# Starting credits for the semaphores that hand buffers back between engines, with every wait on them raised by one

A Trainium2 kernel in raw Bass, reviewed for correctness before it was run.

## The reference

~~~python
import numpy as np
import jax
import jax.numpy as jnp
def _softmax(x, axis=-1):
    return jax.nn.softmax(x, axis=axis)
def _gelu(x):
    return jax.nn.gelu(x, approximate=True)
def _silu(x):
    return jax.nn.silu(x)
def _sigmoid(x):
    return jax.nn.sigmoid(x)
def _layernorm(x, axis=-1, eps=1e-05):
    m = jnp.mean(x, axis=axis, keepdims=True)
    v = jnp.var(x, axis=axis, keepdims=True)
    return (x - m) / jnp.sqrt(v + eps)
def _scatter_add(tgt, idx, src, axis=0):
    return tgt.at[idx].add(src)
def _segment_sum(src, seg, n):
    return jax.ops.segment_sum(src, seg, n)
kernel_name = 'mk_gnn_resnorm_d1_gnn_r8_a9337d'
def setup_inputs(seed: int=0):
    np.random.seed(seed)
    _w = jnp.asarray
    def _rec_inputs():
        import jax
        import jax.numpy as jnp
        _gk = jax.random.key(seed)
        x = -0.000202 + 1 * jax.random.normal(jax.random.fold_in(_gk, 1), (12500, 64), jnp.float32)
        _s = jax.random.randint(jax.random.fold_in(_gk, 2), (100000,), 0, 12500, jnp.int32)
        _d = jax.random.randint(jax.random.fold_in(_gk, 3), (100000,), 0, 12500, jnp.int32)
        _loop = jnp.arange(12500, dtype=jnp.int32)
        src = jnp.concatenate([_s, _d, _loop])
        dst = jnp.concatenate([_d, _s, _loop])
        _o = jnp.argsort(dst, stable=True)
        src = src[_o]
        dst = dst[_o]
        edge_attr_16 = -5.3897e-05 + 0.999841 * jax.random.normal(jax.random.fold_in(_gk, 11), (212500, 16), jnp.float32)
        return (x, src, dst, edge_attr_16)
    x, src, dst, edge_attr_16 = _rec_inputs()
    def _L0_gnn_setup():
        import jax, jax.numpy as jnp
        import numpy as np
        N, E, D, ED, H, O = (12500, 200000, 64, 16, 64, 64)
        key = jax.random.key(seed)
        ks = jax.random.split(key, 8)
        fan_in = 2 * D + ED
        s = 1.0 / np.sqrt(fan_in)
        return {'x': jax.random.normal(ks[0], (N, D), dtype=jnp.float32), 'edge_attr': jax.random.normal(ks[1], (E, ED), dtype=jnp.float32), 'edge_index': jax.random.randint(ks[2], (2, E), 0, N, dtype=jnp.int32), 'W1': jax.random.normal(ks[3], (fan_in, H), dtype=jnp.float32) * s, 'b1': jnp.zeros((H,), dtype=jnp.float32), 'W2': jax.random.normal(ks[4], (2 * H + ED, H), dtype=jnp.float32) * s, 'b2': jnp.zeros((H,), dtype=jnp.float32), 'W3': jax.random.normal(ks[5], (2 * H + ED, O), dtype=jnp.float32) * s, 'b3': jnp.zeros((O,), dtype=jnp.float32)}
    _L0_gnn_all = _L0_gnn_setup()
    _L0_gnn_in = {k: v for k, v in _L0_gnn_all.items() if k in ('W1', 'b1', 'W2', 'b2', 'W3', 'b3')}
    del _L0_gnn_all
    return {'x': x, 'src': src, 'dst': dst, 'edge_attr_16': edge_attr_16, 'L0_gnn_W1': _L0_gnn_in['W1'], 'L0_gnn_b1': _L0_gnn_in['b1'], 'L0_gnn_W2': _L0_gnn_in['W2'], 'L0_gnn_b2': _L0_gnn_in['b2'], 'L0_gnn_W3': _L0_gnn_in['W3'], 'L0_gnn_b3': _L0_gnn_in['b3']}
def reference(x, src, dst, edge_attr_16, L0_gnn_W1, L0_gnn_b1, L0_gnn_W2, L0_gnn_b2, L0_gnn_W3, L0_gnn_b3):
    import jax
    import jax.numpy as jnp
    def _L0_gnn_ref(x, edge_attr, edge_index, W1, b1, W2, b2, W3, b3):
        import jax, jax.numpy as jnp
        import numpy as np
        N, E, D, ED, H, O = (12500, 200000, 64, 16, 64, 64)
        src = edge_index[0]
        dst = edge_index[1]
        n_nodes = x.shape[0]
        def conv(h, W, b):
            m = jnp.concatenate([h[dst], h[src], edge_attr], axis=1) @ W + b
            return jax.ops.segment_sum(m, dst, num_segments=n_nodes)
        h = jax.nn.relu(conv(x, W1, b1))
        h = jax.nn.relu(conv(h, W2, b2))
        return conv(h, W3, b3)
    edge_index = jnp.stack([src, dst])
    x = _layernorm(x + _L0_gnn_ref(x, edge_attr_16, edge_index, L0_gnn_W1, L0_gnn_b1, L0_gnn_W2, L0_gnn_b2, L0_gnn_W3, L0_gnn_b3), axis=-1)
    return x
_drawn_inputs = setup_inputs
def setup_inputs(seed=0):
    import zlib
    import numpy as np
    out = dict(_drawn_inputs(seed))
    spreads = {'L0_gnn_b1': (0.0, 0.1), 'L0_gnn_b2': (0.0, 0.577), 'L0_gnn_b3': (0.0, 0.8)}
    factors = {}
    for name, (base, spread) in spreads.items():
        noise = np.random.default_rng([zlib.crc32(name.encode()), seed]).standard_normal(out[name].shape)
        drawn = base * np.exp(spread * noise) if base else spread * noise
        out[name] = jnp.asarray(drawn.astype(out[name].dtype))
    for name, factor in factors.items():
        out[name] = (out[name] * factor).astype(out[name].dtype)
    return out
~~~

## The kernel before

This version passed the check below.

~~~python
import concourse.bass as bass
from concourse import mybir
from contextlib import ExitStack
def gnn_kernel(nc, x, src, dst, edge_attr, weights, out):
    fp32 = mybir.dt.float32
    i32 = mybir.dt.int32
    ALU = mybir.AluOpType
    ACT = mybir.ActivationFunctionType
    X = mybir.AxisListType.X
    N, D = x.shape
    E, ED = edge_attr.shape
    P = nc.NUM_PARTITIONS
    LAYERS = len(weights)
    TILES = -(-N // P)
    NP = TILES * P
    NODE_REST = N - (TILES - 1) * P
    J = 16
    GROUP = P * J
    GROUPS = -(-E // GROUP)
    RING = 4
    ROUNDS = GROUPS // RING
    assert GROUPS == ROUNDS * RING and GROUPS <= P
    REST = E - (GROUPS - 1) * GROUP
    REST_P, REST_J = divmod(REST, J)
    S = D + ED + 1
    BT = 7
    B = BT * P
    BATCHES = TILES // BT
    assert BATCHES * BT == TILES
    BANK = 512
    CUTS = [(0, BANK), (BANK, B)]
    SHIFT = P.bit_length() - 1
    EPS = 1e-5
    DMA = 16
    feats = [x] + [nc.dram_tensor(f"feats_{n}", (NP, D), fp32).ap() for n in range(1, LAYERS)]
    src_groups = src[0:(GROUPS - 1) * GROUP].rearrange("(g p j) -> p g j", p=P, j=J)
    dst_groups = dst[0:(GROUPS - 1) * GROUP].rearrange("(g p j) -> p g j", p=P, j=J)
    attr_groups = edge_attr[0:(GROUPS - 1) * GROUP, :].rearrange("(g p j) c -> g p (j c)", p=P, j=J)
    ctx = ExitStack()
    with ctx:
        def sb(name, shape, dt=fp32):
            return ctx.enter_context(nc.sbuf_tensor(name, shape, dt))
        def pb(name, shape):
            return ctx.enter_context(nc.psum_tensor(name, shape, fp32))
        def sem(name):
            return ctx.enter_context(nc.semaphore(name))
        sums = sb("sums", [S, NP])
        own = sb("own", [S, NP])
        rows = sb("rows", [P, RING, J, S])
        masks = sb("masks", [P, 2, J, P])
        src_all = sb("src_all", [P, GROUPS, J], i32)
        dst_all = sb("dst_all", [P, GROUPS, J], i32)
        dst_f = sb("dst_f", [P, GROUPS, J])
        src_stage = sb("src_stage", [P, RING, J], i32)
        attr_stage = sb("attr_stage", [P, RING, J * ED])
        ident = sb("ident", [P, P])
        iota_sb = sb("iota_sb", [P, P])
        tile_base = sb("tile_base", [P, TILES])
        ends = sb("ends", [P, 2, GROUPS])
        group_ends = sb("group_ends", [P, 2])
        tile_span = sb("tile_span", [1, GROUPS, 2], i32)
        span_nodes = sb("span_nodes", [1, GROUPS, 2], i32)
        w_own = [sb(f"w_own{n}", [S, D]) for n in range(LAYERS)]
        w_sum = [sb(f"w_sum{n}", [S, D]) for n in range(LAYERS)]
        pick_deg = sb("pick_deg", [S, D])
        act_t = sb("act_t", [D, B])
        node_rows = sb("node_rows", [P, 2, BT, D])
        x_rows = sb("x_rows", [P, 2, BT, D])
        sq = sb("sq", [P, BT, D])
        mean = sb("mean", [P, BT])
        var = sb("var", [P, BT])
        std = sb("std", [P, BT])
        rstd = sb("rstd", [P, BT])
        eps = sb("eps", [P, 1])
        zeros = sb("zeros", [D, 1])
        part = pb("part", [P, 2, BANK])
        deg_ps = pb("deg_ps", [P, 2 * BANK])
        conv_ps = pb("conv_ps", [P, 2 * BANK])
        turn_ps = pb("turn_ps", [P, BANK])
        iota_ps = pb("iota_ps", [P, BANK])
        iota = iota_ps[:, 0:P]
        turned = turn_ps[:, 0:BT * D].rearrange("p (t d) -> p t d", d=D)
        def per_node(v):
            return v[:, :].rearrange("p (t a) -> p t a", a=1).to_broadcast([P, BT, D])
        consts_ready = sem("consts_ready")
        zeros_ready = sem("zeros_ready")
        lists_cleared = sem("lists_cleared")
        src_loaded = sem("src_loaded")
        dst_loaded = sem("dst_loaded")
        w_loaded = sem("w_loaded")
        x_loaded = [sem(f"x_loaded{b}") for b in range(2)]
        x_turned = sem("x_turned")
        x_kept = sem("x_kept")
        ends_ready = sem("ends_ready")
        ends_turned = sem("ends_turned")
        group_ends_ready = sem("group_ends_ready")
        group_ends_turned = sem("group_ends_turned")
        span_ready = sem("span_ready")
        src_staged = [sem(f"src_staged{s}") for s in range(RING)]
        rows_landed = [sem(f"rows_landed{s}") for s in range(RING)]
        rows_used = [sem(f"rows_used{s}") for s in range(RING)]
        attr_landed = [sem(f"attr_landed{s}") for s in range(RING)]
        attr_copied = [sem(f"attr_copied{s}") for s in range(RING)]
        masks_ready = sem("masks_ready")
        part_ready = sem("part_ready")
        part_taken = sem("part_taken")
        layer_summed = sem("layer_summed")
        deg_ready = sem("deg_ready")
        own_scaled = sem("own_scaled")
        conv_ready = sem("conv_ready")
        act_ready = sem("act_ready")
        own_kept = sem("own_kept")
        sums_cleared = sem("sums_cleared")
        act_turned = sem("act_turned")
        nodes_ready = sem("nodes_ready")
        nodes_stored = [sem(f"nodes_stored{b}") for b in range(2)]
        dve_step = sem("dve_step")
        norm_step = sem("norm_step")
        var_ready = sem("var_ready")
        std_ready = sem("std_ready")
        block = ctx.enter_context(nc.Block())
        @block.sync
        def _(sp):
            sp.wait_ge(lists_cleared, 2)
            last = GROUPS - 1
            for edges, groups, held, loaded in ((src, src_groups, src_all, src_loaded),
                                                (dst, dst_groups, dst_all, dst_loaded)):
                sp.dma_start(held[:, 0:last, :], groups).then_inc(loaded, DMA)
                tail = edges[last * GROUP:last * GROUP + REST_P * J].rearrange("(p j) -> p j", j=J)
                sp.dma_start(held[0:REST_P, last, :], tail).then_inc(loaded, DMA)
                tail = edges[E - REST_J:E].rearrange("(p j) -> p j", p=1)
                sp.dma_start(held[REST_P:REST_P + 1, last, 0:REST_J], tail).then_inc(loaded, DMA)
            for n, (w, b) in enumerate(weights):
                sp.dma_start(w_own[n][0:D, :], w[0:D, :]).then_inc(w_loaded, DMA)
                sp.dma_start(w_sum[n][0:D + ED, :], w[D:2 * D + ED, :]).then_inc(w_loaded, DMA)
                sp.dma_start(w_sum[n][D + ED:S, :], b.rearrange("(a d) -> a d", a=1)).then_inc(w_loaded, DMA)
            def load_x(batch, slot, partial):
                at = batch * B
                count = NODE_REST if partial else P
                sp.dma_start(x_rows[:, slot, 0:BT - 1, :],
                             x[bass.ds(at, (BT - 1) * P), :].rearrange("(t p) d -> p t d", p=P)
                             ).then_inc(x_loaded[slot], DMA)
                sp.dma_start(x_rows[0:count, slot, BT - 1, :],
                             x[bass.ds(at + (BT - 1) * P, count), :]).then_inc(x_loaded[slot], DMA)
            for s in range(RING):
                sp.dma_start(attr_stage[:, s, :], attr_groups[s, :, :]).then_inc(attr_landed[s], DMA)
            for slot in range(2):
                load_x(slot, slot, False)
            with sp.Fori(1, BATCHES // 2 - 1) as i:
                for slot in range(2):
                    sp.wait_ge(x_turned, 2 * i + slot - 1)
                    load_x(2 * i + slot, slot, False)
            for batch in (BATCHES - 2, BATCHES - 1):
                sp.wait_ge(x_turned, batch - 1)
                load_x(batch, batch % 2, batch == BATCHES - 1)
            with sp.Fori(1, ROUNDS - 1) as i:
                for s in range(RING):
                    sp.wait_ge(attr_copied[s], i)
                    sp.dma_start(attr_stage[:, s, :], attr_groups[i * RING + s, :, :]).then_inc(attr_landed[s], DMA)
            for s in range(RING):
                g = (ROUNDS - 1) * RING + s
                sp.wait_ge(attr_copied[s], ROUNDS - 1)
                if g < last:
                    sp.dma_start(attr_stage[:, s, :], attr_groups[g, :, :]).then_inc(attr_landed[s], DMA)
                else:
                    sp.dma_start(attr_stage[0:REST_P, s, :],
                                 edge_attr[last * GROUP:last * GROUP + REST_P * J, :]
                                 .rearrange("(p j) c -> p (j c)", j=J)).then_inc(attr_landed[s], DMA)
                    sp.dma_start(attr_stage[REST_P:REST_P + 1, s, 0:REST_J * ED],
                                 edge_attr[E - REST_J:E, :].rearrange("(p j) c -> p (j c)", p=1)
                                 ).then_inc(attr_landed[s], DMA)
            for layer in range(LAYERS - 1):
                done = layer * BATCHES
                table = feats[layer + 1].rearrange("(b t p) d -> b p t d", p=P, t=BT)
                with sp.Fori(0, BATCHES // 2) as i:
                    for slot in range(2):
                        sp.wait_ge(nodes_ready, done + 2 * i + slot + 1)
                        sp.dma_start(table[2 * i + slot, :, :, :], node_rows[:, slot, :, :]).then_inc(nodes_stored[slot], DMA)
            done = (LAYERS - 1) * BATCHES
            def store(batch, slot, partial):
                count = NODE_REST if partial else P
                sp.dma_start(out[bass.ds(batch * B, (BT - 1) * P), :].rearrange("(t p) d -> p t d", p=P),
                             node_rows[:, slot, 0:BT - 1, :]).then_inc(nodes_stored[slot], DMA)
                sp.dma_start(out[bass.ds(batch * B + (BT - 1) * P, count), :],
                             node_rows[0:count, slot, BT - 1, :]).then_inc(nodes_stored[slot], DMA)
            for slot in range(2):
                load_x(slot, slot, False)
            with sp.Fori(0, BATCHES // 2 - 2) as i:
                for slot in range(2):
                    sp.wait_ge(nodes_ready, done + 2 * i + slot + 1)
                    store(2 * i + slot, slot, False)
                    load_x(2 * i + slot + 2, slot, False)
            for batch in range(BATCHES - 4, BATCHES):
                sp.wait_ge(nodes_ready, done + batch + 1)
                store(batch, batch % 2, batch == BATCHES - 1)
                if batch + 2 < BATCHES:
                    load_x(batch + 2, batch % 2, batch + 2 == BATCHES - 1)
            for slot in range(2):
                sp.wait_ge(nodes_stored[slot], DMA * (LAYERS + 1) * BATCHES // 2)
        @block.gpsimd
        def _(pool):
            nc.gpsimd.iota(iota_sb[:, :], pattern=[[1, P]], base=0, channel_multiplier=0,
                           allow_small_or_imprecise_dtypes=True).then_inc(consts_ready, 1)
            nc.gpsimd.iota(tile_base[:, :], pattern=[[P, TILES]], base=0, channel_multiplier=0,
                           allow_small_or_imprecise_dtypes=True).then_inc(consts_ready, 1)
            nc.gpsimd.memset(ident[:, :], 0.0).then_inc(consts_ready, 1)
            nc.gpsimd.memset(pick_deg[:, :], 0.0).then_inc(consts_ready, 1)
            pool.wait_ge(consts_ready, 4)
            nc.gpsimd.affine_select(out=ident[:, :], in_=ident[:, :], compare_op=ALU.not_equal, fill=1.0,
                                    base=0, pattern=[[-1, P]], channel_multiplier=1).then_inc(consts_ready, 1)
            nc.gpsimd.affine_select(out=pick_deg[:, :], in_=pick_deg[:, :], compare_op=ALU.not_equal, fill=1.0,
                                    base=-(S - 1), pattern=[[0, D]], channel_multiplier=1).then_inc(consts_ready, 1)
            for layer in range(LAYERS):
                if layer:
                    for slot in range(2):
                        pool.wait_ge(nodes_stored[slot], DMA * layer * BATCHES // 2)
                with pool.Fori(0, ROUNDS) as i:
                    use = pool.compute_val(i + layer * ROUNDS)
                    staged = pool.compute_val(i + (layer * ROUNDS + 1))
                    for s in range(RING):
                        pool.wait_ge(src_loaded, 3 * DMA)
                        pool.wait_ge(src_staged[s], staged)
                        pool.wait_ge(rows_used[s], use)
                        for j in range(J):
                            nc.gpsimd.indirect_dma_start(
                                rows[:, s, j, 0:D], None, feats[layer],
                                bass.IndirectOffsetOnAxis(ap=src_stage[:, s, j:j + 1], axis=0),
                            ).then_inc(rows_landed[s], DMA)
                if layer < LAYERS - 1:
                    with pool.Fori(0, BATCHES) as b:
                        used = pool.compute_val(b + (layer * BATCHES + 1))
                        pool.wait_ge(zeros_ready, 1)
                        pool.wait_ge(conv_ready, used)
                        nc.gpsimd.tensor_copy(sums[0:D, bass.ds(b * B, B)],
                                              zeros[:, :].to_broadcast([D, B])).then_inc(sums_cleared, 1)
        @block.scalar
        def _(act):
            def stage(layer, i, rest=False):
                for s in range(RING):
                    use = i + layer * ROUNDS
                    act.wait_ge(rows_landed[s], use * (J * DMA))
                    nc.scalar.copy(src_stage[:, s, :], src_all[:, i * RING + s, :]).then_inc(src_staged[s], 1)
                    if layer == 0:
                        act.wait_ge(attr_landed[s], (i + 1 + (rest and s == RING - 1)) * DMA)
                        act.wait_ge(rows_used[s], i)
                        nc.scalar.copy(rows[:, s, :, D:D + ED],
                                       attr_stage[:, s, :].rearrange("p (j c) -> p j c", c=ED)
                                       ).then_inc(attr_copied[s], 1)
            act.wait_ge(src_loaded, 3 * DMA)
            stage(0, 0)
            with act.Fori(0, BATCHES) as b:
                act.wait_ge(x_turned, b + 1)
                nc.scalar.copy(own[0:D, bass.ds(b * B, B)], conv_ps[0:D, 0:B]).then_inc(x_kept, 1)
            with act.Fori(1, ROUNDS - 1) as i:
                stage(0, i)
            stage(0, ROUNDS - 1, rest=True)
            for layer in range(LAYERS):
                if layer:
                    with act.Fori(0, ROUNDS) as i:
                        stage(layer, i)
                done = layer * BATCHES
                func = ACT.Relu if layer < LAYERS - 1 else ACT.Copy
                with act.Fori(0, BATCHES) as b:
                    act.wait_ge(conv_ready, b + (done + 1))
                    act.wait_ge(act_turned, b + done)
                    if layer < LAYERS - 1:
                        act.wait_ge(own_kept, b + done)
                    nc.scalar.activation(act_t[:, :], conv_ps[0:D, 0:B], func).then_inc(act_ready, 1)
                    if layer == LAYERS - 1:
                        act.wait_ge(var_ready, b + 1)
                        nc.scalar.activation(std[:, :], var[:, :], ACT.Sqrt, bias=eps[:, 0:1],
                                             scale=1.0 / D).then_inc(std_ready, 1)
        @block.vector
        def _(dve):
            steps = [0]
            def ordered(ins):
                ins.then_inc(dve_step, 1)
                steps[0] += 1
                dve.wait_ge(dve_step, steps[0])
            nc.vector.memset(src_all[:, GROUPS - 1, :], 0).then_inc(lists_cleared, 1)
            nc.vector.memset(dst_all[:, GROUPS - 1, :], NP - 1).then_inc(lists_cleared, 1)
            nc.vector.memset(rows[:, :, :, S - 1:S], 1.0)
            nc.vector.memset(eps[:, :], EPS)
            for w in w_own:
                nc.vector.memset(w[D:S, :], 0.0)
            nc.vector.memset(zeros[:, :], 0.0).then_inc(zeros_ready, 1)
            nc.vector.memset(own[D:S, :], 0.0)
            ordered(nc.vector.memset(sums[:, :], 0.0))
            dve.wait_ge(consts_ready, 6)
            nc.vector.tensor_copy(iota, iota_sb[:, :])
            dve.wait_ge(dst_loaded, 3 * DMA)
            ordered(nc.vector.tensor_copy(dst_f[:, :, :], dst_all[:, :, :]))
            nc.vector.tensor_reduce(ends[:, 0, :], dst_f[:, :, :], axis=X, op=ALU.min)
            nc.vector.tensor_reduce(ends[:, 1, :], dst_f[:, :, :], axis=X, op=ALU.max).then_inc(ends_ready, 1)
            dve.wait_ge(ends_turned, 1)
            nc.vector.tensor_reduce(group_ends[0:GROUPS, 0:1], deg_ps[0:GROUPS, 0:P], axis=X, op=ALU.min)
            nc.vector.tensor_reduce(group_ends[0:GROUPS, 1:2], deg_ps[0:GROUPS, P:2 * P], axis=X,
                                    op=ALU.max).then_inc(group_ends_ready, 1)
            dve.wait_ge(group_ends_turned, 1)
            ordered(nc.vector.tensor_copy(span_nodes[:, :, :],
                                          deg_ps[0:1, BANK:BANK + 2 * GROUPS].rearrange("p (e g) -> p g e", e=2)))
            nc.vector.tensor_scalar(tile_span[:, :, :], span_nodes[:, :, :], SHIFT, None,
                                    ALU.arith_shift_right).then_inc(span_ready, 1)
            dve.wait_ge(span_ready, 1)
            pairs = dve.alloc_register("dve_pairs")
            before = dve.alloc_register("dve_before")
            dve.reg_mov(pairs, 0)
            for layer in range(LAYERS):
                width = S if layer == 0 else D
                def take_part(k, t):
                    dve.wait_ge(part_ready, k)
                    dve.wait_ge(part_taken, k)
                    here = sums[0:width, bass.ds(t * P, P)]
                    return nc.vector.tensor_tensor(here, part[0:width, (k + 1) % 2, 0:P], here, ALU.add)
                ordered(nc.vector.memset(part[:, :, 0:P], 0.0))
                dve.reg_mov(before, 0)
                if layer:
                    dve.wait_ge(sums_cleared, layer * BATCHES)
                with dve.Fori(0, GROUPS) as g:
                    first = dve.value_load(tile_span[0:1, g, 0:1], min_val=0, max_val=TILES - 1)
                    last = dve.value_load(tile_span[0:1, g, 1:2], min_val=0, max_val=TILES - 1)
                    with dve.Fori(first, last + 1) as t:
                        k = dve.snap(pairs, min_val=0, max_val=LAYERS * GROUPS * TILES)
                        nc.vector.scalar_tensor_tensor(
                            out=masks[:, k % 2, :, :],
                            in0=dst_f[:, g, :].rearrange("p (j a) -> p j a", a=1).to_broadcast([P, J, P]),
                            scalar=tile_base[:, bass.ds(t, 1)],
                            in1=iota.rearrange("p (a n) -> p a n", a=1).to_broadcast([P, J, P]),
                            op0=ALU.subtract, op1=ALU.is_equal).then_inc(masks_ready, 1)
                        take_part(k, dve.snap(before, min_val=0, max_val=TILES - 1)).then_inc(part_taken, 1)
                        dve.reg_mov(before, t)
                        dve.reg_add(pairs, pairs, 1)
                take_part(dve.snap(pairs, min_val=0, max_val=LAYERS * GROUPS * TILES),
                          dve.snap(before, min_val=0, max_val=TILES - 1)).then_inc(layer_summed, 1)
                done = layer * BATCHES
                with dve.Fori(0, BATCHES // 2) as i:
                    for slot in range(2):
                        n = 2 * i + slot
                        here = own[0:D, bass.ds(n * B, B)]
                        if layer == 0:
                            dve.wait_ge(deg_ready, n + 1)
                            dve.wait_ge(x_kept, BATCHES)
                            nc.vector.tensor_tensor(here, deg_ps[0:D, 0:B], here, ALU.mult).then_inc(own_scaled, 1)
                        if layer < LAYERS - 1:
                            dve.wait_ge(act_ready, n + (done + 1))
                            dve.wait_ge(deg_ready, n + (done + 1))
                            nc.vector.tensor_tensor(here, deg_ps[0:D, 0:B], act_t[:, :],
                                                    ALU.mult).then_inc(own_kept, 1)
                            dve.wait_ge(act_turned, n + (done + 1))
                            dve.wait_ge(nodes_stored[slot], (i + layer * BATCHES // 2) * DMA)
                            nc.vector.tensor_copy(node_rows[:, slot, :, :], turned).then_inc(nodes_ready, 1)
                        else:
                            def ordered_norm(ins, step):
                                ins.then_inc(norm_step, 1)
                                dve.wait_ge(norm_step, n * 5 + step)
                            z = node_rows[:, slot, :, :]
                            dve.wait_ge(act_turned, n + (done + 1))
                            dve.wait_ge(x_loaded[slot], (i + (BATCHES // 2 + 1)) * 2 * DMA)
                            dve.wait_ge(nodes_stored[slot], (i * 2 + layer * BATCHES // 2) * DMA)
                            ordered_norm(nc.vector.tensor_tensor(z, turned, x_rows[:, slot, :, :], ALU.add), 1)
                            ordered_norm(nc.vector.tensor_reduce(mean[:, :], z, axis=X, op=ALU.add), 2)
                            ordered_norm(nc.vector.scalar_tensor_tensor(
                                out=z, in0=per_node(mean), scalar=-1.0 / D, in1=z, op0=ALU.mult, op1=ALU.add), 3)
                            ordered_norm(nc.vector.tensor_tensor(sq[:, :, :], z, z, ALU.mult), 4)
                            nc.vector.tensor_reduce(var[:, :], sq[:, :, :], axis=X, op=ALU.add).then_inc(var_ready, 1)
                            dve.wait_ge(std_ready, n + 1)
                            ordered_norm(nc.vector.reciprocal(rstd[:, :], std[:, :]), 5)
                            nc.vector.tensor_tensor(z, z, per_node(rstd), ALU.mult).then_inc(nodes_ready, 1)
        @block.tensor
        def _(pe):
            pe.wait_ge(consts_ready, 6)
            pe.wait_ge(ends_ready, 1)
            nc.tensor.transpose(deg_ps[0:GROUPS, 0:P], ends[:, 0, :], ident[:, :])
            nc.tensor.transpose(deg_ps[0:GROUPS, P:2 * P], ends[:, 1, :], ident[:, :]).then_inc(ends_turned, 1)
            pe.wait_ge(group_ends_ready, 1)
            for e in range(2):
                last = nc.tensor.transpose(deg_ps[0:1, BANK + e * GROUPS:BANK + (e + 1) * GROUPS],
                                           group_ends[0:GROUPS, e:e + 1], ident[0:GROUPS, 0:GROUPS])
            last.then_inc(group_ends_turned, 1)
            with pe.Fori(0, BATCHES // 2) as i:
                for slot in range(2):
                    n = pe.compute_val(2 * i + slot)
                    loaded = pe.compute_val((i + 1) * 2 * DMA)
                    pe.wait_ge(consts_ready, 6)
                    pe.wait_ge(x_loaded[slot], loaded)
                    pe.wait_ge(x_kept, n)
                    for t in range(BT):
                        last = nc.tensor.transpose(conv_ps[0:D, t * P:(t + 1) * P], x_rows[:, slot, t, :], ident[:, :])
                    last.then_inc(x_turned, 1)
            pe.wait_ge(span_ready, 1)
            pe.wait_ge(w_loaded, 3 * LAYERS * DMA)
            pairs = pe.alloc_register("pe_pairs")
            pe.reg_mov(pairs, 0)
            for layer in range(LAYERS):
                width = S if layer == 0 else D
                with pe.Fori(0, ROUNDS) as i:
                    landed = pe.compute_val((i + (1 + layer * ROUNDS)) * (J * DMA))
                    copied = pe.compute_val(i + 1)
                    for s in range(RING):
                        g = i * RING + s
                        first = pe.value_load(tile_span[0:1, g, 0:1], min_val=0, max_val=TILES - 1)
                        last = pe.value_load(tile_span[0:1, g, 1:2], min_val=0, max_val=TILES - 1)
                        pe.wait_ge(span_ready, 1)
                        pe.wait_ge(rows_landed[s], landed)
                        if layer == 0:
                            pe.wait_ge(attr_copied[s], copied)
                        with pe.Fori(first, last + 1) as t:
                            k = pe.snap(pairs, min_val=0, max_val=LAYERS * GROUPS * TILES)
                            pe.wait_ge(masks_ready, k + 1)
                            pe.wait_ge(part_taken, k)
                            for j in range(J):
                                mm = nc.tensor.matmul(part[0:width, k % 2, 0:P], rows[:, s, j, 0:width],
                                                      masks[:, k % 2, j, :], start=(j == 0), stop=(j == J - 1))
                            mm.then_inc(part_ready, 1)
                            pe.reg_add(pairs, pairs, 1)
                        pe.drain().then_inc(rows_used[s], 1)
                done = layer * BATCHES
                pe.wait_ge(layer_summed, layer + 1)
                if layer:
                    pe.wait_ge(own_kept, done)
                with pe.Fori(0, BATCHES) as b:
                    before = pe.compute_val(b + done)
                    this = pe.compute_val(b + (done + 1))
                    if layer < LAYERS - 1:
                        pe.wait_ge(own_kept, before)
                        for lo, hi in CUTS:
                            last = nc.tensor.matmul(deg_ps[0:D, lo:hi], pick_deg[:, :],
                                                    sums[:, bass.ds(b * B + lo, hi - lo)], start=True, stop=True)
                        last.then_inc(deg_ready, 1)
                    if layer == 0:
                        pe.wait_ge(own_scaled, b + 1)
                    pe.wait_ge(act_ready, before)
                    for lo, hi in CUTS:
                        nc.tensor.matmul(conv_ps[0:D, lo:hi], w_own[layer][:, :],
                                         own[:, bass.ds(b * B + lo, hi - lo)], start=True, stop=False)
                        last = nc.tensor.matmul(conv_ps[0:D, lo:hi], w_sum[layer][:, :],
                                                sums[:, bass.ds(b * B + lo, hi - lo)], start=False, stop=True)
                    last.then_inc(conv_ready, 1)
                    pe.wait_ge(consts_ready, 6)
                    pe.wait_ge(act_ready, this)
                    pe.wait_ge(nodes_ready, before)
                    for t in range(BT):
                        last = nc.tensor.transpose(turn_ps[:, t * D:(t + 1) * D], act_t[:, t * P:(t + 1) * P],
                                                   ident[0:D, 0:D])
                    last.then_inc(act_turned, 1)
_INS = ["x", "src", "dst", "edge_attr_16", "L0_gnn_W1", "L0_gnn_b1", "L0_gnn_W2", "L0_gnn_b2",
        "L0_gnn_W3", "L0_gnn_b3"]
def kernel(**inputs):
    import numpy as _np
    import concourse.bacc as _bacc
    from concourse import mybir as _mybir
    from concourse.bass_utils import run_bass_kernel_spmd as _run
    nc = _bacc.Bacc("TRN2", target_bir_lowering=False, num_devices=1)
    arrays, aps = {}, {}
    for name in _INS:
        a = _np.ascontiguousarray(inputs[name])
        arrays[f"in_{name}"] = a
        aps[name] = nc.dram_tensor(f"in_{name}", a.shape, _mybir.dt.from_np(a.dtype), kind="ExternalInput").ap()
    out = nc.dram_tensor("out_0", inputs["x"].shape, _mybir.dt.float32, kind="ExternalOutput").ap()
    weights = [(aps[f"L0_gnn_W{n}"], aps[f"L0_gnn_b{n}"]) for n in (1, 2, 3)]
    gnn_kernel(nc, aps["x"], aps["src"], aps["dst"], aps["edge_attr_16"], weights, out)
    r = _run(nc, [arrays], core_ids=[0])
    return r.results[0]["out_0"]
~~~

## The change

Most semaphores that return a buffer to its producer used to be waited on at zero in the first trip. Each semaphore in `handed_back` now gets one increment from the engine that owns it, at the head of that engine's program, to say that the buffer starts out free. All waits on those semaphores rise by one, so every first-trip wait has a real increment behind it. The two remaining waits for zero DMA completions are left out by peeling or by a Python test.

~~~diff
--- before.py
+++ after.py
@@ -117,8 +117,11 @@
         dve_step = sem("dve_step")
         norm_step = sem("norm_step")
         var_ready = sem("var_ready")
         std_ready = sem("std_ready")
+        handed_back = {"PE": [*rows_used, x_turned, part_ready, act_turned],
+                       "DVE": [part_taken, own_kept, nodes_ready],
+                       "ACT": [x_kept, act_ready]}
         block = ctx.enter_context(nc.Block())
         @block.sync
         def _(sp):
             sp.wait_ge(lists_cleared, 2)
@@ -147,12 +150,12 @@
             for slot in range(2):
                 load_x(slot, slot, False)
             with sp.Fori(1, BATCHES // 2 - 1) as i:
                 for slot in range(2):
-                    sp.wait_ge(x_turned, 2 * i + slot - 1)
+                    sp.wait_ge(x_turned, 2 * i + slot)
                     load_x(2 * i + slot, slot, False)
             for batch in (BATCHES - 2, BATCHES - 1):
-                sp.wait_ge(x_turned, batch - 1)
+                sp.wait_ge(x_turned, batch)
                 load_x(batch, batch % 2, batch == BATCHES - 1)
             with sp.Fori(1, ROUNDS - 1) as i:
                 for s in range(RING):
                     sp.wait_ge(attr_copied[s], i)
@@ -173,9 +176,9 @@
                 done = layer * BATCHES
                 table = feats[layer + 1].rearrange("(b t p) d -> b p t d", p=P, t=BT)
                 with sp.Fori(0, BATCHES // 2) as i:
                     for slot in range(2):
-                        sp.wait_ge(nodes_ready, done + 2 * i + slot + 1)
+                        sp.wait_ge(nodes_ready, 2 * i + (done + slot + 2))
                         sp.dma_start(table[2 * i + slot, :, :, :], node_rows[:, slot, :, :]).then_inc(nodes_stored[slot], DMA)
             done = (LAYERS - 1) * BATCHES
             def store(batch, slot, partial):
                 count = NODE_REST if partial else P
@@ -186,13 +189,13 @@
             for slot in range(2):
                 load_x(slot, slot, False)
             with sp.Fori(0, BATCHES // 2 - 2) as i:
                 for slot in range(2):
-                    sp.wait_ge(nodes_ready, done + 2 * i + slot + 1)
+                    sp.wait_ge(nodes_ready, 2 * i + (done + slot + 2))
                     store(2 * i + slot, slot, False)
                     load_x(2 * i + slot + 2, slot, False)
             for batch in range(BATCHES - 4, BATCHES):
-                sp.wait_ge(nodes_ready, done + batch + 1)
+                sp.wait_ge(nodes_ready, done + batch + 2)
                 store(batch, batch % 2, batch == BATCHES - 1)
                 if batch + 2 < BATCHES:
                     load_x(batch + 2, batch % 2, batch + 2 == BATCHES - 1)
             for slot in range(2):
@@ -214,13 +217,12 @@
                 if layer:
                     for slot in range(2):
                         pool.wait_ge(nodes_stored[slot], DMA * layer * BATCHES // 2)
                 with pool.Fori(0, ROUNDS) as i:
-                    use = pool.compute_val(i + layer * ROUNDS)
-                    staged = pool.compute_val(i + (layer * ROUNDS + 1))
+                    use = pool.compute_val(i + (layer * ROUNDS + 1))
                     for s in range(RING):
                         pool.wait_ge(src_loaded, 3 * DMA)
-                        pool.wait_ge(src_staged[s], staged)
+                        pool.wait_ge(src_staged[s], use)
                         pool.wait_ge(rows_used[s], use)
                         for j in range(J):
                             nc.gpsimd.indirect_dma_start(
                                 rows[:, s, j, 0:D], None, feats[layer],
@@ -237,20 +239,23 @@
         def _(act):
             def stage(layer, i, rest=False):
                 for s in range(RING):
                     use = i + layer * ROUNDS
-                    act.wait_ge(rows_landed[s], use * (J * DMA))
+                    if layer or not isinstance(i, int) or i:
+                        act.wait_ge(rows_landed[s], use * (J * DMA))
                     nc.scalar.copy(src_stage[:, s, :], src_all[:, i * RING + s, :]).then_inc(src_staged[s], 1)
                     if layer == 0:
                         act.wait_ge(attr_landed[s], (i + 1 + (rest and s == RING - 1)) * DMA)
-                        act.wait_ge(rows_used[s], i)
+                        act.wait_ge(rows_used[s], i + 1)
                         nc.scalar.copy(rows[:, s, :, D:D + ED],
                                        attr_stage[:, s, :].rearrange("p (j c) -> p j c", c=ED)
                                        ).then_inc(attr_copied[s], 1)
+            for handed in handed_back["ACT"]:
+                act.sem_inc(handed, 1)
             act.wait_ge(src_loaded, 3 * DMA)
             stage(0, 0)
             with act.Fori(0, BATCHES) as b:
-                act.wait_ge(x_turned, b + 1)
+                act.wait_ge(x_turned, b + 2)
                 nc.scalar.copy(own[0:D, bass.ds(b * B, B)], conv_ps[0:D, 0:B]).then_inc(x_kept, 1)
             with act.Fori(1, ROUNDS - 1) as i:
                 stage(0, i)
             stage(0, ROUNDS - 1, rest=True)
@@ -261,11 +266,11 @@
                 done = layer * BATCHES
                 func = ACT.Relu if layer < LAYERS - 1 else ACT.Copy
                 with act.Fori(0, BATCHES) as b:
                     act.wait_ge(conv_ready, b + (done + 1))
-                    act.wait_ge(act_turned, b + done)
+                    act.wait_ge(act_turned, b + (done + 1))
                     if layer < LAYERS - 1:
-                        act.wait_ge(own_kept, b + done)
+                        act.wait_ge(own_kept, b + (done + 1))
                     nc.scalar.activation(act_t[:, :], conv_ps[0:D, 0:B], func).then_inc(act_ready, 1)
                     if layer == LAYERS - 1:
                         act.wait_ge(var_ready, b + 1)
                         nc.scalar.activation(std[:, :], var[:, :], ACT.Sqrt, bias=eps[:, 0:1],
@@ -276,8 +281,10 @@
             def ordered(ins):
                 ins.then_inc(dve_step, 1)
                 steps[0] += 1
                 dve.wait_ge(dve_step, steps[0])
+            for handed in handed_back["DVE"]:
+                dve.sem_inc(handed, 1)
             nc.vector.memset(src_all[:, GROUPS - 1, :], 0).then_inc(lists_cleared, 1)
             nc.vector.memset(dst_all[:, GROUPS - 1, :], NP - 1).then_inc(lists_cleared, 1)
             nc.vector.memset(rows[:, :, :, S - 1:S], 1.0)
             nc.vector.memset(eps[:, :], EPS)
@@ -307,10 +314,10 @@
             dve.reg_mov(pairs, 0)
             for layer in range(LAYERS):
                 width = S if layer == 0 else D
                 def take_part(k, t):
-                    dve.wait_ge(part_ready, k)
-                    dve.wait_ge(part_taken, k)
+                    dve.wait_ge(part_ready, k + 1)
+                    dve.wait_ge(part_taken, k + 1)
                     here = sums[0:width, bass.ds(t * P, P)]
                     return nc.vector.tensor_tensor(here, part[0:width, (k + 1) % 2, 0:P], here, ALU.add)
                 ordered(nc.vector.memset(part[:, :, 0:P], 0.0))
                 dve.reg_mov(before, 0)
@@ -332,30 +339,31 @@
                         dve.reg_add(pairs, pairs, 1)
                 take_part(dve.snap(pairs, min_val=0, max_val=LAYERS * GROUPS * TILES),
                           dve.snap(before, min_val=0, max_val=TILES - 1)).then_inc(layer_summed, 1)
                 done = layer * BATCHES
-                with dve.Fori(0, BATCHES // 2) as i:
+                def node_batches(i):
                     for slot in range(2):
                         n = 2 * i + slot
                         here = own[0:D, bass.ds(n * B, B)]
                         if layer == 0:
                             dve.wait_ge(deg_ready, n + 1)
-                            dve.wait_ge(x_kept, BATCHES)
+                            dve.wait_ge(x_kept, BATCHES + 1)
                             nc.vector.tensor_tensor(here, deg_ps[0:D, 0:B], here, ALU.mult).then_inc(own_scaled, 1)
                         if layer < LAYERS - 1:
-                            dve.wait_ge(act_ready, n + (done + 1))
+                            dve.wait_ge(act_ready, n + (done + 2))
                             dve.wait_ge(deg_ready, n + (done + 1))
                             nc.vector.tensor_tensor(here, deg_ps[0:D, 0:B], act_t[:, :],
                                                     ALU.mult).then_inc(own_kept, 1)
-                            dve.wait_ge(act_turned, n + (done + 1))
-                            dve.wait_ge(nodes_stored[slot], (i + layer * BATCHES // 2) * DMA)
+                            dve.wait_ge(act_turned, n + (done + 2))
+                            if layer or not isinstance(i, int):
+                                dve.wait_ge(nodes_stored[slot], (i + layer * BATCHES // 2) * DMA)
                             nc.vector.tensor_copy(node_rows[:, slot, :, :], turned).then_inc(nodes_ready, 1)
                         else:
                             def ordered_norm(ins, step):
                                 ins.then_inc(norm_step, 1)
                                 dve.wait_ge(norm_step, n * 5 + step)
                             z = node_rows[:, slot, :, :]
-                            dve.wait_ge(act_turned, n + (done + 1))
+                            dve.wait_ge(act_turned, n + (done + 2))
                             dve.wait_ge(x_loaded[slot], (i + (BATCHES // 2 + 1)) * 2 * DMA)
                             dve.wait_ge(nodes_stored[slot], (i * 2 + layer * BATCHES // 2) * DMA)
                             ordered_norm(nc.vector.tensor_tensor(z, turned, x_rows[:, slot, :, :], ALU.add), 1)
                             ordered_norm(nc.vector.tensor_reduce(mean[:, :], z, axis=X, op=ALU.add), 2)
@@ -365,10 +373,19 @@
                             nc.vector.tensor_reduce(var[:, :], sq[:, :, :], axis=X, op=ALU.add).then_inc(var_ready, 1)
                             dve.wait_ge(std_ready, n + 1)
                             ordered_norm(nc.vector.reciprocal(rstd[:, :], std[:, :]), 5)
                             nc.vector.tensor_tensor(z, z, per_node(rstd), ALU.mult).then_inc(nodes_ready, 1)
+                if layer == 0:
+                    node_batches(0)
+                    with dve.Fori(1, BATCHES // 2) as i:
+                        node_batches(i)
+                else:
+                    with dve.Fori(0, BATCHES // 2) as i:
+                        node_batches(i)
         @block.tensor
         def _(pe):
+            for handed in handed_back["PE"]:
+                pe.sem_inc(handed, 1)
             pe.wait_ge(consts_ready, 6)
             pe.wait_ge(ends_ready, 1)
             nc.tensor.transpose(deg_ps[0:GROUPS, 0:P], ends[:, 0, :], ident[:, :])
             nc.tensor.transpose(deg_ps[0:GROUPS, P:2 * P], ends[:, 1, :], ident[:, :]).then_inc(ends_turned, 1)
@@ -378,13 +395,13 @@
                                            group_ends[0:GROUPS, e:e + 1], ident[0:GROUPS, 0:GROUPS])
             last.then_inc(group_ends_turned, 1)
             with pe.Fori(0, BATCHES // 2) as i:
                 for slot in range(2):
-                    n = pe.compute_val(2 * i + slot)
+                    kept = pe.compute_val(2 * i + (slot + 1))
                     loaded = pe.compute_val((i + 1) * 2 * DMA)
                     pe.wait_ge(consts_ready, 6)
                     pe.wait_ge(x_loaded[slot], loaded)
-                    pe.wait_ge(x_kept, n)
+                    pe.wait_ge(x_kept, kept)
                     for t in range(BT):
                         last = nc.tensor.transpose(conv_ps[0:D, t * P:(t + 1) * P], x_rows[:, slot, t, :], ident[:, :])
                     last.then_inc(x_turned, 1)
             pe.wait_ge(span_ready, 1)
@@ -406,9 +423,9 @@
                             pe.wait_ge(attr_copied[s], copied)
                         with pe.Fori(first, last + 1) as t:
                             k = pe.snap(pairs, min_val=0, max_val=LAYERS * GROUPS * TILES)
                             pe.wait_ge(masks_ready, k + 1)
-                            pe.wait_ge(part_taken, k)
+                            pe.wait_ge(part_taken, k + 1)
                             for j in range(J):
                                 mm = nc.tensor.matmul(part[0:width, k % 2, 0:P], rows[:, s, j, 0:width],
                                                       masks[:, k % 2, j, :], start=(j == 0), stop=(j == J - 1))
                             mm.then_inc(part_ready, 1)
@@ -416,30 +433,30 @@
                         pe.drain().then_inc(rows_used[s], 1)
                 done = layer * BATCHES
                 pe.wait_ge(layer_summed, layer + 1)
                 if layer:
-                    pe.wait_ge(own_kept, done)
+                    pe.wait_ge(own_kept, done + 1)
                 with pe.Fori(0, BATCHES) as b:
-                    before = pe.compute_val(b + done)
-                    this = pe.compute_val(b + (done + 1))
+                    handed = pe.compute_val(b + (done + 1))
+                    made = pe.compute_val(b + (done + 2))
                     if layer < LAYERS - 1:
-                        pe.wait_ge(own_kept, before)
+                        pe.wait_ge(own_kept, handed)
                         for lo, hi in CUTS:
                             last = nc.tensor.matmul(deg_ps[0:D, lo:hi], pick_deg[:, :],
                                                     sums[:, bass.ds(b * B + lo, hi - lo)], start=True, stop=True)
                         last.then_inc(deg_ready, 1)
                     if layer == 0:
                         pe.wait_ge(own_scaled, b + 1)
-                    pe.wait_ge(act_ready, before)
+                    pe.wait_ge(act_ready, handed)
                     for lo, hi in CUTS:
                         nc.tensor.matmul(conv_ps[0:D, lo:hi], w_own[layer][:, :],
                                          own[:, bass.ds(b * B + lo, hi - lo)], start=True, stop=False)
                         last = nc.tensor.matmul(conv_ps[0:D, lo:hi], w_sum[layer][:, :],
                                                 sums[:, bass.ds(b * B + lo, hi - lo)], start=False, stop=True)
                     last.then_inc(conv_ready, 1)
                     pe.wait_ge(consts_ready, 6)
-                    pe.wait_ge(act_ready, this)
-                    pe.wait_ge(nodes_ready, before)
+                    pe.wait_ge(act_ready, made)
+                    pe.wait_ge(nodes_ready, handed)
                     for t in range(BT):
                         last = nc.tensor.transpose(turn_ps[:, t * D:(t + 1) * D], act_t[:, t * P:(t + 1) * P],
                                                    ident[0:D, 0:D])
                     last.then_inc(act_turned, 1)
~~~

## The check

The check is the build for the chip, then a run in the instruction-level simulator with its race detector on. The run must end, and the outputs must be finite and agree with the reference within bounds. The ways it can end:

A. it passes
B. a data race: two accesses to the same memory (SBUF, PSUM or DRAM) that nothing orders, a PSUM bank conflict among them
C. a semaphore race: a wait that different increments can meet, or an increment or clear that is not ordered with a wait and can change what the wait sees
D. deadlock or hang: instructions wait on each other for ever, whether the build finds the cycle, the simulator stops, or the run times out
E. NaN or inf turns up in an output or on the way
F. wrong values: finite, but they differ from the reference by more than the check allows
G. a read of memory that was never written or still holds another tile's data, or an access out of bounds
H. the build refuses the kernel: no space, an operand or instruction that the hardware rules do not allow, or a check of the builder such as low-precision accumulation
I. the chip stops the program with an error

## The review, before the run

**Constants.** TILES = 98, BATCHES = 14, GROUPS = 104, ROUNDS = 26. Buffers, shapes, dtypes, matmul flags and arithmetic are unchanged, so the risk lies in counts, ordering and the build.

**Every wait on a credited semaphore must move by exactly one:**
- `rows_used[s]`: Pool waits `use = i + (layer * ROUNDS + 1)` and ACT waits `i + 1`. Round 0 meets the credit; round i needs i drains. The merged `use` equals the old `staged`, so `src_staged`, which has no credit, keeps its value.
- `x_turned`: sync loads batch n ≥ 2 after `2 * i + slot`, or `batch` in the tail. That is the credit plus n−1 turned batches, so batch n−2 has left the slot. ACT's `b + 2` is the credit plus b+1.
- `x_kept`: PE's `kept` = n+1; DVE's `BATCHES + 1` = 15 = 1 + 14.
- `part_ready`: `k + 1` in `take_part` means pairs 0..k−1 are done. The mask for pair k+1 still follows pair k−1's matmuls.
- `part_taken`: `k + 1` on PE and DVE. The end of a layer increments `layer_summed` instead, so the count still equals `pairs` plus the credit across layers.
- `act_turned`: ACT waits `b + (done + 1)`; DVE waits `n + (done + 2)` in both branches.
- `act_ready`: PE waits `handed`, then `made`; DVE waits `n + (done + 2)`.
- `own_kept`: ACT `b + (done + 1)`, PE `done + 1` and `handed`. At layer 2 PE needs 29 = 1 + 28, and two layers produce 28.
- `nodes_ready`: sync `2 * i + (done + slot + 2)` twice and `done + batch + 2`; PE `handed`.

No old wait on these remains. `deg_ready`, `conv_ready`, `own_scaled`, `masks_ready` and `layer_summed` have no credit and keep their values.

**Order of the credits.** Each loop over `handed_back` opens its engine's program, before any wait, and the same engine makes every later increment of that semaphore. Credits are therefore counted first, and wait v+1 names the increment that v named before. The PSUM page of the Trainium skill warns that a sequencer increment does not prove earlier engine work finished. Here no earlier work exists, and later increments still ride on the producing instruction or on `pe.drain()`.

**Deadlock.** ACT's first `rows_used` wait and DVE's first `part_ready` wait now need PE, whose credits precede its `consts_ready` wait. PE's first `x_kept`, `part_taken` and `nodes_ready` waits need ACT or DVE credits, also issued first. No cycle appears.

**Early credits against initialisation.** PE's first write to `part` still waits on `masks_ready`, which DVE raises after `ordered(nc.vector.memset(part[:, :, 0:P], 0.0))`. A `rows_used` credit frees columns 0:D+ED only, while the DVE memset writes column S−1. `turn_ps` and `act_t` have no earlier user.

**Dropped waits.** `stage(0, 0)` skips only `rows_landed >= 0`. `stage(0, ROUNDS - 1, rest=True)` has a nonzero integer and keeps its wait; loop variables fail the `isinstance` test and keep theirs. `node_batches(0)` in layer 0 skips only `nodes_stored >= 0`.

**Peeled loop.** One call plus `dve.Fori(1, BATCHES // 2)` gives 7 trips, 14 batches. The helper is called inside its own `layer` iteration, so `layer`, `done` and `here` bind correctly. Trip i ≥ 1 waits i·16 on `nodes_stored[slot]` before reusing `node_rows`.

**Register values.** `k` comes from `snap` inside the loop, and `k + 1` was already used by PE's `masks_ready` wait and the `part` index. DVE's node loop gains a few distinct wait values, while Pool and PE compute no more than before.

**Least trusted place.** The mixture of `sem_inc` with `then_inc` on one semaphore: the race detector must accept the credit as ordered before the engine's own increments. Program order on one engine supplies that.

A 86%, B 2%, C 5%, D 3%, E 0.5%, F 1%, G 0.5%, H 1.5%, I 0.5%

Forecast: A

## The result

The version passed the check.

## Which parts matter

Each of these was run through the same check:

- the change without its part at lines 410 to 441 (from `pe.wait_ge(part_taken, k)`) of the kernel before: failed with a data race ("RaceCondition: Single-core race (core 0) / WRITE(act_t) without proper synchronization with prior op READ(act_t) which is PE instruction #3325, but this WRITE is only synchronized with PE instructions through #3324. / Prior Instruction I-2649 :  PE Matmult wait:S[nodes_ready]>=R[PE_PE___fori_2614_i_snap_2617] out=[dt.float32@turn_ps_set:[[512, 128], [1, 64]]] in=[dt.float32@ident_set:[[128, 64], [1, 64]], dt.float32@act_t_set:[[896, 64], [1, 128]]] start_tensor_calc=True stop_tensor_calc=True is_transpose=True tile_size=(64, 128) tile_position=(0, 0) ")

## Why

The change adds one to the count of twelve semaphores (four of them in the list `rows_used`). The counts keep their old meaning if every wait on them moves by one, the credit lands before the engine's own increments, and the two places with a dropped wait keep their counts.

**The run with a part left out.** Without the part from `pe.wait_ge(part_taken, k)` on, the credits stay but PE's waits in the pair loop and the node loop keep their old values. That run failed with a race: a write of `act_t` against a PE transpose that reads `act_t`.

The code gives the reason. The old wait `pe.wait_ge(act_ready, this)` asks for b + done + 1. ACT's credit already supplies one, so batch b's transposes can start after only b + done activations, before ACT has written that batch's `act_t`. ACT's own wait, `act.wait_ge(act_turned, b + (done + 1))`, covers only the transposes of earlier batches. The write then has `conv_ready` as its latest tie to PE, and the conv matmuls that raise it stand before the transposes in code order. That fits the message's "only synchronized with PE instructions through #3324".

With `made` = b + done + 2, the transposes wait for the credit plus this batch's activation.

**One semaphore, two meanings.** `act_ready` tells PE both that `conv_ps` is free (`handed`) and that `act_t` is full (`made`). `x_turned`, `act_turned` and `nodes_ready` also serve in both ways. A credit is meant for the "free" waits, but it shifts the "full" ones as well. The diff raises these too:
- ACT's `act.wait_ge(x_turned, b + 2)`.
- DVE's `dve.wait_ge(act_turned, n + (done + 2))` in both branches.
- Sync's `sp.wait_ge(nodes_ready, 2 * i + (done + slot + 2))` in both loops, and `done + batch + 2` in the tail.

Any of these left at its old value would let a consumer read one batch early (not run singly).

**Pairs.** `dve.wait_ge(part_ready, k + 1)` is met for k = 0 by the credit, and DVE then adds a half of `part` that its ordered memset has zeroed. For larger k it needs pairs 0 to k−1. PE's `pe.wait_ge(part_taken, k + 1)` keeps the same distance. The last `take_part` of a layer raises `layer_summed` instead, so `part_taken` stays at `pairs` plus one across layers.

**Ring slots.** In round i, Pool's `use` needs the credit plus i + layer * ROUNDS drains. It equals the old `staged`, so one value serves both `src_staged` and `rows_used`.

**Order of increments.** Each `sem_inc` loop is first in the program of the engine that makes all later increments of that semaphore. No wait precedes it, so the raised first waits cannot block the credits.

**Dropped waits.** `stage(0, 0)` and `node_batches(0)` in layer 0 omit only waits for zero. One call plus `dve.Fori(1, BATCHES // 2)` still makes seven trips.

**What the evidence does not settle.** The omitted part held several waits, and only one failure was reported. What the unraised `part_taken`, `own_kept` and `nodes_ready` waits, or the `act_ready` wait on `before`, would do alone was not run. No run leaves out the credits or the peeling. The kernel before passed with its waits at zero, so the runs do not show that the check needs the credits.

## On a chip

Nothing shown is a chip run. The Trainium skill's PSUM page says that a sequencer increment does not prove that earlier engine work has finished; by the code, the credits come before any such work, and `rows_used` is raised on `pe.drain()`, which that page accepts as a completion signal. Whether every semaphore starts at zero on a chip is not shown.

## The review in hindsight

The forecast was right. The deciding step was the sweep headed "Every wait on a credited semaphore must move by exactly one", together with the finding that each credit comes first in the program of the engine that makes the later increments.

The run with a part left out confirms the sweep at one entry: "`act_ready`: PE waits `handed`, then `made`". For PE that entry gave only the two names, with neither the counts nor the buffers. Counting it out would have shown that `handed` frees `conv_ps` and `made` says `act_t` is full, so the old value would start the transposes one activation early.

The "Least trusted place" was the mixture of `sem_inc` and `then_inc`. The pass shows that the check accepts it here. The failing run put the danger in waits left at their old value.

## What to carry to other kernels

When a semaphore gets a starting credit, list every wait on it in every engine and raise each by the same amount. Include the waits that mean "data is ready" as well as those that mean "buffer is free". A data wait left at its old value lets the consumer run one trip early: here, PE's pair-loop and node-loop waits left unraised together gave a race between the write and the read of `act_t`, which the code traces to one `act_ready` wait. Issue the credit before any wait, from the engine that makes the later increments, so that the order of counts holds by program order. Check also that any initialisation of the buffer by another engine is still waited for, since the credit no longer says anything about it.
